# A change to a kernel

A Trainium2 kernel in raw Bass. Each change is traced through the code before it is run; then its result is given, and at the end why.

## The inputs

From the reference program:

~~~python
kernel_name = 'mk_gps_d1_gnn_r32_99d6c5'
~~~

The reference program's inputs, by name, type and shape:

~~~text
x: float32 [3125, 256]
src: int32 [53125]
dst: int32 [53125]
L0_gnn_W: float32 [256, 256]
L0_gnn_a_src: float32 [8, 32]
L0_gnn_a_dst: float32 [8, 32]
L0_mix_Wqkv: float32 [768, 256]
L0_mix_bqkv: float32 [768]
L0_mix_Wproj: float32 [256, 256]
L0_mix_bproj: float32 [256]
L0_mix_temperature: float32 [1, 8, 1, 1]
L0_ffn_W1: float32 [256, 1024]
L0_ffn_b1: float32 [1024]
L0_ffn_Wg: float32 [1024, 8]
L0_ffn_bg: float32 [8]
L0_ffn_Wd: float32 [8, 1024, 256]
L0_ffn_bd: float32 [8, 256]
~~~

## The kernel

This version passes the check below. Parts that the changes do not touch are left out, as marked.

~~~python
import concourse.bass as bass
from concourse import mybir
from contextlib import ExitStack
F32, BF16, I32 = mybir.dt.float32, mybir.dt.bfloat16, mybir.dt.int32
ALU, ACT, AX = mybir.AluOpType, mybir.ActivationFunctionType, mybir.AxisListType
ds = bass.ds
N, C, H, D = 3125, 256, 8, 32
P, T = 125, 25
E = 2 * 25000 + N
EP = 128
ET = -(-E // EP)
SLOTS = 8
# ... lines 13 to 15 left out
XW = C + H
ROW = 3 * XW
NACC = N + EP
HID, NE = 1024, 8
ST = (N + NE * 127) // 128
HROW = HID + C
# ... lines 22 to 26 left out
SCALE = float(D) ** 0.25
PRE = 8
class Stage:
    def __init__(self, sem, pre=PRE):
        self.sem, self.pre = sem, pre
# ... lines 32 to 35 left out
def build(nc, x, src, dst, dst0, W, a_src, WqkvT, bqkv, WprojT, bproj, temp, W1, b1, Wg, bg, Wd, bd, out,
          table, hidden):
    with ExitStack() as ctx:
# ... lines 39 to 56 left out
        def over(a, parts, off, dims):
            return bass.AP(a.tensor, a.offset + off, [[a.ap[0][0], parts], *dims])
        def at(a, t, lo=0, hi=None):
            hi = a.shape[-1] if hi is None else hi
            return a[:, ds(t, 1), lo:hi].rearrange("p o c -> p (o c)")
        ident = sb("ident", [128, 128])
        W_sb, slot_i, slot_hi, slot_lo, order_f, order_i, order_p = region(
            [("W_sb", [128, 2, XW], F32)],
# ... lines 65 to 77 left out
        dloc_set = sb("dloc_set", [128, ET])
        dloc_tile = sb("dloc_tile", [128, ET])
        span = sb("span", [128, 1])
        span_all = sb("span_all", [128, 1])
        span_i = sb("span_i", [128, 1], I32)
# ... lines 83 to 90 left out
        normeps = sb("normeps", [P, 2 * H])
# ... lines 92 to 105 left out
        hmax = sb("hmax", [P, H])
        hmaxall = sb("hmaxall", [P, H])
# ... lines 108 to 111 left out
        raw_all, kkx0, qkv, ss, ss2, nrm, rcp, rn, mixo = region(
            [("raw_all", [P, T, XW], F32)],
# ... lines 114 to 116 left out
        (tb_all, acc, wsum, hp, h0, h1, hT, dxn, dxs, gl,
         lg_all, ex, r_a, r_b, r_c, r_d, r_e, r_f, r_g, r_h, ev32, is_lo, is_hi, spread, hs0, hs1, hs2, hs3) = region(
            [("tb_all", [P, T, ROW], BF16)],
            [("acc", [128, 2, NACC], F32), ("wsum", [128, NACC], F32)],
            [("hp", [P, 2, HID], F32), ("h0", [P, HID], F32), ("h1", [P, HID], F32), ("hT", [128, 8, P], F32),
             ("dxn", [P, 2, C], F32), ("dxs", [128, 2, 2, P], F32), ("gl", [128, P], F32),
             ("lg_all", [P, T, NE], F32), ("ex", [P, T, NE], F32), ("r_a", [P, T, NE], F32), ("r_b", [P, T, NE], F32),
# ... lines 124 to 127 left out
        (xnT_all, W1_sb, b1_bc, bd_bc, TQ, nn, rnn, yT) = region(
            [("xnT_all", [128, 2, N], F32)],
            [("W1_sb", [128, 2, HID], F32), ("b1_bc", [P, HID], F32), ("bd_bc", [128, NE * C], F32),
# ... lines 131 to 156 left out
        hb = [h0, h1]
# ... lines 158 to 160 left out
        B = [bank(f"bank{i}") for i in range(8)]
        psG = [B[0], B[1]]
        psN = [B[5], B[6]]
        psH = [3, 0]
        names = []
        def sem(name):
            names.append(name)
            return ctx.enter_context(nc.semaphore(name))
        stages = []
        def stage(name, pre=PRE):
            s = Stage(sem(name), pre)
            stages.append(s)
# ... lines 173 to 179 stand in the diff
        hs_in = [sem(f"hs_in{b}") for b in range(4)]
        out_done = [sem(f"out_done{b}") for b in range(4)]
        dve_chain, pool_chain, kx_ready, kx_turned, r_shifted, r_chosen, r_counts, r_spread, r_ordered = (sem(s) for s in (
            "dve_chain", "pool_chain", "kx_ready", "kx_turned", "r_shifted", "r_chosen", "r_counts", "r_spread", "r_ordered"))
        consts, routed, acc_clear = sem("consts"), sem("routed"), sem("acc_clear")
        waited = {k: sem(f"waited_{k}") for k in ("act", "dve", "pool", "pe")}
        (a_xn, a_tr, a_xs, a_xnT, a_mm, a_raw, a_y, a_hi, a_r1, a_mid, a_lo) = (stage(s) for s in (
            "a_xn", "a_tr", "a_xs", "a_xnT", "a_mm", "a_raw", "a_y", "a_hi", "a_r1", "a_mid", "a_lo"))
        g_idx, g_oh, g_mm, g_acc = (stage(s) for s in ("g_idx", "g_oh", "g_mm", "g_acc"))
        g_do, g_dist = stage("g_do"), stage("g_dist")
        r_idx, r_oh, r_acc = stage("r_idx"), stage("r_oh"), stage("r_acc")
        r_mm = stage("r_mm", 12)
        (k_xs, k_mm, k_qkv, k_sq, k_ss, k_mx, k_nrm, k_rc, k_rn, k_kn, k_kkv, k_kc, k_acc) = (
            stage(s) for s in ("k_xs", "k_mm", "k_qkv", "k_sq", "k_ss", "k_mx", "k_nrm", "k_rc", "k_rn", "k_kn", "k_kkv",
                               "k_kc", "k_acc"))
        (q_qd, q_t, q_qq, q_s, q_qT, q_f0, q_f, q_p, q_T, q_tq, q_nr, q_nn, q_rn, q_yev, q_pm, q_mo) = (
            stage(s) for s in ("q_qd", "q_t", "q_qq", "q_s", "q_qT", "q_f0", "q_f", "q_p", "q_T", "q_tq", "q_nr", "q_nn",
                               "q_rn", "q_yev", "q_pm", "q_mo"))
# ... lines 198 to 207 stand in the diff
                body(i * 2 + 1, 1, i)
            body(T - 1, 0, T // 2)
        def skewed(e, front, back):
            front(0, 0, 0)
            with e.Fori(0, T // 2) as i:
                front(i * 2 + 1, 1, i)
                back(i * 2, 0, i)
                front(i * 2 + 2, 0, i + 1)
                back(i * 2 + 1, 1, i)
            back(T - 1, 0, T // 2)
        def pipeline(e, count, unroll, *bodies):
            lead = max(l for _, l in bodies)
# ... lines 220 to 239 left out
        def if_spread(e):
            return e.If(e.value_load(span_i[0:1, 0:1], min_val=0, max_val=N) > WIN - 1)
        def row_bc(a, n, parts):
            return bass.AP(a.tensor, a.offset, [[0, parts], [1, n]])
        block = ctx.enter_context(nc.Block())
        @block.sync
        def _(sp):
# ... lines 247 to 252 left out
            for s in stages:
                sp.sem_inc(s.sem, s.pre)
# ... lines 255 to 264 left out
            def table_out(t, b, i):
                sp.wait_ge(a_lo.sem, a_lo.done(t))
                sp.dma_start(table[ds(t * P, P), :], at(tb_all, t)).then_inc(tab_out, 16)
# ... lines 268 to 270 left out
            for c in range(5):
                sp.dma_start(mixo[:, 5 * c:5 * c + 5, :],
                             hidden[5 * c * P:5 * (c + 1) * P, HID:HROW].rearrange("(t p) c -> p t c", p=P)).then_inc(xb_in, 16)
            sp.wait_ge(k_mm.sem, k_mm.done(T - 1))
            sp.wait_ge(consts, 1)
            sp.dma_start(Wg_sb[:, :, 0:NE], Wg.rearrange("(k p) e -> p k e", p=128)).then_inc(late_in, 16)
            sp.dma_start(W1_sb[:, :, :], W1.rearrange("(k p) n -> p k n", p=128)).then_inc(late_in, 16)
            sp.dma_start(b1_bc[:, :], row_bc(b1, HID, P)).then_inc(late_in, 16)
            sp.dma_start(bd_bc[:, :], row_bc(bd, NE * C, 128)).then_inc(late_in, 16)
            sp.wait_ge(g_final, 1)
            sp.wait_ge(q_mo.sem, q_mo.done(T - 1))
            for e in range(NE):
                sp.dma_start(Wd_sb[:, :, e * C:(e + 1) * C], Wd[e].rearrange("(k p) c -> p k c", p=128)).then_inc(wd_in, 16)
            def x1_store(t, b, i):
                sp.wait_ge(c_x1.sem, c_x1.done(t))
                sp.dma_start(hidden[ds(t * P, P), HID:HROW], at(mixo, t)).then_inc(x1_out, 16)
# ... lines 287 to 294 stand in the diff
            sp.wait_ge(tab_out, 16 * T)
            def out_stored(s, b, i):
                sp.wait_ge(out_done[b], i * 16 + 16)
                sp.sem_inc(e_scd.sem, 1)
            pipeline(sp, ST, 4, (out_stored, 0))
        @block.gpsimd
        def _(pool):
            n = [0]
            def link(ins):
                n[0] += 1
                ins.then_inc(pool_chain, 1)
                pool.wait_ge(pool_chain, n[0])
            def gate():
                pool.sem_inc(waited["pool"], 1)
# ... lines 309 to 319 left out
            link(pool.memset(headmask[:, :], 0.0))
            for hq in range(4):
                link(pool.memset(headmask[D * hq:D * hq + D, D * hq:D * hq + D], 1.0))
            link(pool.tensor_copy(blockones[:, :], headmask[:, :]))
            link(pool.memset(rones[:, :], 1.0))
            link(pool.affine_select(out=rtri[:, :], in_=rones[:, :], compare_op=ALU.is_gt, fill=0.0, base=0,
                                    pattern=[[1, P]], channel_multiplier=-1))
            link(pool.memset(Wg_sb[:, :, :], 0.0))
            link(pool.memset(Mdiag[:, :, :], 0.0))
            pool.memset(Mlin[:, :, :], 0.0).then_inc(consts, 1)
            def keep_xnT(t, b, i):
                pool.wait_ge(a_xs.sem, a_xs.done(t))
# ... lines 332 to 339 stand in the diff
                pool.tensor_tensor(x_all[:, 5 * c:5 * c + 5, :], x_all[:, 5 * c:5 * c + 5, :],
                                   over(bproj_bc[:, :], P, 0, [[0, 5], [1, C]]), ALU.add).then_inc(xb_made, 1)
# ... lines 342 to 349 stand in the diff
            def gather(u, b, i):
                pool.wait_ge(g_mm.sem, g_mm.ago(u, 2))
                gate()
                pool.tensor_copy(iidx[:, b, :], src_sb[:, ds(u * SLOTS, SLOTS)]).then_inc(g_idx.sem, 1)
                pool.wait_ge(g_idx.sem, g_idx.done(u))
                gate()
                for j in range(SLOTS):
                    pool.indirect_dma_start(out=rows[:, b, j, :], out_offset=None, in_=table,
                                            in_offset=bass.IndirectOffsetOnAxis(ap=iidx[:, b, j:j + 1], axis=0)
                                            ).then_inc(rows_in[b], 16)
            pipeline(pool, SETS, 2, (gather, 0))
            def regather(u, b, i):
                pool.wait_ge(r_mm.sem, u * SLOTS + (r_mm.pre - SLOTS))
                gate()
                pool.tensor_copy(iidx[:, b, :], src_sb[:, ds(u * SLOTS, SLOTS)]).then_inc(r_idx.sem, 1)
                pool.wait_ge(r_idx.sem, r_idx.done(u))
                gate()
                for j in range(SLOTS):
# ... lines 368 to 374 stand in the diff
            pool.wait_ge(d_hout.sem, d_hout.done(T - 1))
            pool.wait_ge(x1_out, 16 * T)
            pool.wait_ge(routed, 1)
            def fetch(s, b, i):
                pool.wait_ge(e_o.sem, e_o.ago(s, 4))
                pool.wait_ge(e_scd.sem, e_scd.ago(s, 8))
                gate()
                pool.tensor_copy(ix[:, b:b + 1], order_i[:, ds(s, 1)]).then_inc(e_ix.sem, 1)
                pool.wait_ge(e_ix.sem, e_ix.done(s))
                gate()
                pool.indirect_dma_start(out=hsb[b % 4][:, :], out_offset=None, in_=hidden,
                                        in_offset=bass.IndirectOffsetOnAxis(ap=ix[:, b:b + 1], axis=0),
                                        bounds_check=N - 1, oob_is_err=False).then_inc(hs_in[b % 4], 16)
            def put(s, b, i):
                pool.wait_ge(e_o.sem, e_o.done(s))
                gate()
                pool.indirect_dma_start(out=out, out_offset=bass.IndirectOffsetOnAxis(ap=ix[:, b:b + 1], axis=0),
# ... lines 392 to 395 left out
        def _(act):
            def gate():
                act.sem_inc(waited["act"], 1)
            act.wait_ge(stats_v, 1)
            act.activation(rstd[:, :], var[:, :], ACT.Sqrt).then_inc(stats_s, 1)
            def keep(t, b, i):
                act.wait_ge(a_tr.sem, a_tr.done(t))
                act.wait_ge(a_mm.sem, a_mm.ago(t, 2))
                act.wait_ge(a_xnT.sem, a_xnT.ago(t, 2))
                act.activation(xs[:, b, :, :], over(B[2 + b][:, :], 128, 0, [[P, 2], [1, P]]), ACT.Copy).then_inc(a_xs.sem, 1)
            def raw(t, b, i):
                act.wait_ge(a_mm.sem, a_mm.done(t))
# ... lines 408 to 415 stand in the diff
                act.activation(at(tb_all, t, 0, C), yw[:, b, :], ACT.Copy).then_inc(a_hi.sem, 1)
            def part_mid(t, b, i):
                act.wait_ge(a_r1.sem, a_r1.done(t))
                gate()
                act.activation(at(tb_all, t, C, 2 * C), y1[:, b, :], ACT.Copy).then_inc(a_mid.sem, 1)
            pipeline(act, T, 4, (part_hi, 1), (part_mid, 0))
            def k_stage(t, b, i):
                act.wait_ge(k_mm.sem, k_mm.ago(t, 2))
                gate()
                act.activation(kxs[:, b, :, :], xnT_all[:, :, ds(t * P, P)], ACT.Copy).then_inc(k_xs.sem, 1)
            def k_norm(t, b, i):
                act.wait_ge(k_qkv.sem, k_qkv.done(t))
# ... lines 428 to 433 left out
                act.wait_ge(k_kn.sem, k_kn.done(t))
                act.wait_ge(k_acc.sem, k_acc.ago(t, 2))
                act.activation(kkx[b][:, :, KW:KW + D], kd[:, :, 0:D], ACT.Copy)
                act.activation(over(kc[:, b, :], P, 0, [[D, H], [1, D]]), kd[:, :, 0:D], ACT.Copy).then_inc(k_kc.sem, 1)
            def k_onehot(u, b, i):
                act.wait_ge(g_mm.sem, g_mm.ago(u, 2))
                act.wait_ge(g_oh.sem, g_oh.ago(u, 1))
                gate()
                act.activation(doff[:, :], dloc_set[:, ds(u * SLOTS, SLOTS)], ACT.Copy).then_inc(g_do.sem, 1)
                act.wait_ge(g_do.sem, g_do.done(u))
                for j in range(SLOTS):
                    ins = act.activation(onehot[:, b, j, 0:WIN], iota_bf[:, 0:WIN], ACT.Abs, bias=doff[:, j:j + 1], scale=-1.0)
# ... lines 446 to 452 stand in the diff
            act.wait_ge(a_xnT.sem, a_xnT.done(T - 1))
            def clear_sums(t, b, i):
                if isinstance(t, int) and t == 0:
# ... lines 456 to 462 stand in the diff
                gate()
                act.activation(qd[:, :, 0:D], over(at(q_all, t), P, 0, [[D, H], [1, D]]), ACT.Copy)
                act.activation(qd[:, :, D:48], over(at(q_all, t), P, 0, [[D, H], [1, 16]]), ACT.Copy)
                act.activation(qs[:, :], at(q_all, t), ACT.Copy).then_inc(q_qd.sem, 1)
            def q_turned(t, b, i):
                act.wait_ge(q_t.sem, q_t.done(t))
                act.wait_ge(q_p.sem, q_p.ago(t * 2, 3))
                act.wait_ge(q_tq.sem, q_tq.ago(t, 2))
                act.activation(qT[:, b, :, :], over(B[7][:, :], 128, 0, [[P, 2], [1, P]]), ACT.Copy).then_inc(q_qT.sem, 1)
                act.activation(F0[:, b, :, :], over(B[7][:, :], 128, 0, [[P, 2], [1, P]]), ACT.Square).then_inc(q_f0.sem, 1)
            def q_pairs(h):
                def evacuate(t, b, i):
# ... lines 475 to 483 left out
            def c_stage(t, b, i):
                act.wait_ge(c_mm.sem, c_mm.ago(t, 2))
                gate()
                act.activation(c_w[:, b, :], wsum[:, ds(t * P, P)], ACT.Copy)
                act.activation(c_acc[:, b, :, :], acc[:, :, ds(t * P, P)], ACT.Copy).then_inc(c_in1.sem, 1)
            pipeline(act, T, 2, (c_stage, 0))
            act.wait_ge(stats_v, 2)
            act.activation(rstd[:, :], var[:, :], ACT.Sqrt).then_inc(stats_s, 1)
# ... lines 492 to 495 left out
            def d_gelu(t, b, i):
                act.wait_ge(d_hout.sem, d_hout.ago(t, 2))
                act.wait_ge(d_ht.sem, d_ht.ago(t * 2, 3))
                for hf in range(2):
                    act.wait_ge(d_hb.sem, d_hb.done(t * 2 + hf))
                    act.activation(hb[b][:, 512 * hf:512 * hf + 512], hp[:, b, 512 * hf:512 * hf + 512],
                                   ACT.Gelu).then_inc(d_ge.sem, 1)
            def d_evac(t, b, i):
                act.wait_ge(d_ht.sem, d_ht.done(t * 2 + 1))
                act.wait_ge(d_lm.sem, d_lm.ago(t, 1))
                act.activation(hT[:, 4:8, :], over(B[6][:, :], 128, 0, [[P, 4], [1, P]]), ACT.Copy).then_inc(d_e1.sem, 1)
            def d_partial(t, b, i):
                act.wait_ge(d_lm.sem, d_lm.done(t))
                act.wait_ge(d_ls.sem, d_ls.ago(t, 1))
# ... lines 510 to 516 stand in the diff
                act.activation(hsT[:, b, 1, :], B[5 + 2 * b][:, :], ACT.Copy).then_inc(e_e1.sem, 1)
            pipeline(act, ST, 2, (e_evac, 0))
        @block.vector
        def _(dve):
            n = [0]
            def link(ins):
                n[0] += 1
                ins.then_inc(dve_chain, 1)
                dve.wait_ge(dve_chain, n[0])
            def gate():
                dve.sem_inc(waited["dve"], 1)
            def layer_norm_stats(k):
                def col(c):
# ... lines 530 to 532 left out
                link(dve.tensor_tensor(delta[:, :], col(1), col(4), ALU.subtract))
# ... lines 534 to 536 left out
                dve.tensor_scalar(var[:, :], var[:, :], LN_EPS, None, ALU.add).then_inc(stats_v, 1)
                dve.wait_ge(stats_s, k)
                link(dve.reciprocal(delta[:, :], rstd[:, :]))
                link(dve.tensor_copy(rstd[:, :], delta[:, :]))
                link(dve.scalar_tensor_tensor(nmr[:, :], mean[:, :], -0.5, rstd[:, :], ALU.mult, ALU.mult))
            def row_stats(c):
                dve.wait_ge(x_in[c], 16)
                for t in range(5 * c, 5 * c + 5):
                    dve.bn_stats(st_all[:, t, :], x_all[:, t, :])
            for c in range(3):
                row_stats(c)
            dve.wait_ge(w_in, 32)
            link(dve.tensor_tensor(wa_prod[:, :, :], W_sb[:, :, 0:C], over(asrc_bc[:, :], 128, 0, [[0, 2], [1, C]]), ALU.mult))
            for k in range(2):
                link(dve.tensor_reduce(W_sb[:, k, C:XW], over(wa_prod[:, :, :], 128, k * C, [[D, H], [1, D]]), AX.X, ALU.add))
            for c in range(3, 5):
# ... lines 553 to 559 stand in the diff
                                  ALU.mult, ALU.add).then_inc(a_xn.sem, 1)
            pairs(dve, normalise)
            dve.wait_ge(e_in, 64)
# ... lines 563 to 575 stand in the diff
            link(dve.tensor_copy(wp[1], w1[:, :, :]))
            link(dve.tensor_tensor(wp[2], w1[:, :, :], wp[1], ALU.subtract))
            def weigh(t, b, i):
                dve.wait_ge(a_hi.sem, a_hi.ago(t, 4))
                dve.wait_ge(a_r1.sem, a_r1.ago(t, 4))
                dve.tensor_tensor(over(yw[:, b, :], P, 0, [[D, H], [1, D]]),
                                  over(at(raw_all, t), P, 0, [[D, H], [1, D]]),
                                  over(at(raw_all, t), P, C, [[1, H], [0, D]]), ALU.mult).then_inc(a_y.sem, 1)
            def rest(t, b, i):
                dve.wait_ge(a_hi.sem, a_hi.done(t))
                dve.wait_ge(a_lo.sem, a_lo.ago(t, 4))
                dve.tensor_tensor(y1[:, b, :], yw[:, b, :], at(tb_all, t, 0, C), ALU.subtract).then_inc(a_r1.sem, 1)
            def low(t, b, i):
                dve.wait_ge(a_mid.sem, a_mid.done(t))
                dve.tensor_tensor(at(tb_all, t, 2 * C, 3 * C), y1[:, b, :], at(tb_all, t, C, 2 * C),
                                  ALU.subtract).then_inc(a_lo.sem, 1)
            pipeline(dve, T, 4, (weigh, 3), (rest, 2), (low, 0))
            dve.wait_ge(consts, 1)
            dve.tensor_reduce(partsum[:, :], over(ident[:, :], 128, 8, [[1, NE], [32, 4], [8, 3]]), AX.XY, ALU.add)
            dve.tensor_reduce(gatesum[:, :], over(ident[:, :], 128, 0, [[1, NE], [32, 4]]), AX.X, ALU.add)
            def g_onehot(u, b, i):
                dve.wait_ge(g_mm.sem, g_mm.ago(u, 2))
                dve.tensor_tensor(onehot[:, b, :, 0:WIN], over(iota_bf[:, :], 128, 0, [[0, SLOTS], [1, WIN]]),
                                  over(dloc_set[:, ds(u * SLOTS, SLOTS)], 128, 0, [[1, SLOTS], [0, WIN]]),
                                  ALU.is_equal).then_inc(g_oh.sem, 1)
            def g_add(u, b, i):
                first = dve.value_load(base_row[0:1, ds(u * SLOTS, 1)], min_val=0, max_val=N - 1)
                dve.wait_ge(g_mm.sem, g_mm.done(u))
                dve.wait_ge(g_acc.sem, g_acc.ago(u, 1))
                dve.tensor_tensor(acc[:, :, ds(first, WIN)], acc[:, :, ds(first, WIN)],
# ... lines 606 to 613 stand in the diff
            link(dve.memset(normfac[:, H:], SCALE))
# ... lines 615 to 621 stand in the diff
                    dve.memset(acc[:, :, :], 0.0).then_inc(acc_clear, 1)
                    dve.wait_ge(acc_clear, 2)
            def k_bias(t, b, i):
                dve.wait_ge(k_mm.sem, k_mm.done(t))
                dve.wait_ge(k_acc.sem, k_acc.ago(t, 2))
                dve.tensor_tensor(qkv[:, b, 0:512], B[2][0:P, :], bqkv_bc[:, 0:512], ALU.add)
                dve.tensor_tensor(qkv[:, b, 512:768], B[3][0:P, 0:C], bqkv_bc[:, 512:768], ALU.add).then_inc(k_qkv.sem, 1)
            def k_sums(t, b, i):
                dve.wait_ge(k_sq.sem, k_sq.done(t))
                dve.wait_ge(k_mx.sem, k_mx.ago(t, 1))
                dve.tensor_reduce(ss[:, :], sq[:, :].rearrange("p (a d) -> p a d", d=D), AX.X, ALU.add).then_inc(k_ss.sem, 1)
                dve.wait_ge(k_ss.sem, k_ss.done(t))
                dve.wait_ge(k_nrm.sem, k_nrm.ago(t, 1))
                dve.tensor_tensor(ss2[:, :], ss[:, :], normeps[:, :], ALU.max).then_inc(k_mx.sem, 1)
# ... lines 636 to 659 left out
            for g in range(2):
# ... lines 661 to 663 left out
                    srcA = over(accA[:, :], 128, dd * D, [[D, nd], [1, D]]) if dd < 16 else over(accC[:, :], 128, 66 * g, [[D, 1], [1, D]])
                    ins = dve.tensor_scalar(KV[:, g, dd:dd + nd, :], srcA, f, None, ALU.mult)
                ins.then_inc(kx_ready, 1)
                dve.tensor_scalar(KL[:, g, 0, :], accC[:, 66 * g + D:66 * g + 2 * D], SCALE ** 2 / N, None, ALU.mult)
                dve.tensor_scalar(vsum[:, g:g + 1], accC[:, 66 * g + 2 * D:66 * g + 2 * D + 1], SCALE ** 4 / N, None, ALU.mult)
                dve.tensor_scalar(ksum[:, g:g + 1], accC[:, 132 + 129 * g + 128:132 + 129 * g + 129], SCALE ** 2 / N, None, ALU.mult)
                link(dve.scalar_tensor_tensor(Mgram[:, g, :], accC[:, 132 + 129 * g:132 + 129 * g + 128], 0.5 / N,
                                              headmask[:, :], ALU.mult, ALU.mult))
                dve.transpose(KL[:, g, 2, :], KV[:, g, 0, :])
                link(dve.transpose(KL[:, g, 1, :], KL[:, g, 0, :]))
                for M, k in ((Mdiag, 2), (Mlin, 1)):
                    dve.tensor_tensor(over(M[:, g, :], 128, 0, [[D, 4], [1, D]]), over(KL[:, g, k, :], 128, 0, [[0, 4], [1, D]]),
                                      over(headmask[:, :], 128, 0, [[D, 4], [1, D]]), ALU.mult)
# ... lines 677 to 683 stand in the diff
                for g in range(2):
                    ins = dve.scalar_tensor_tensor(TQ[:, g, :], B[4][:, g * P:(g + 1) * P], ksum[:, g:g + 1],
                                                   qT[:, b, g, :], ALU.add, ALU.mult)
                ins.then_inc(q_tq.sem, 1)
            def q_features(hf):
                def multiply(t, b, i):
                    dve.wait_ge(q_qd.sem, q_qd.done(t))
                    dve.wait_ge(q_s.sem, q_s.ago(t * 8 + 4 * hf, 5))
                    dve.tensor_tensor(over(qq[:, :, :], P, 4 * hf * 16 * D, [[16 * D, 4], [D, 16], [1, D]]),
                                      over(qd[:, :, :], P, 4 * hf * 48, [[48, 4], [0, 16], [1, D]]),
                                      over(qd[:, :, :], P, 4 * hf * 48 + 1, [[48, 4], [1, 16], [1, D]]), ALU.mult).then_inc(q_qq.sem, 1)
                return multiply
            def q_divide(t, b, i):
                dve.wait_ge(q_nr.sem, q_nr.done(t))
                dve.wait_ge(q_rn.sem, q_rn.ago(t, 1))
                dve.tensor_scalar(nn[:, :, :], over(B[4][:, :], 128, 2 * P, [[P, 2], [1, P]]), SCALE ** 4, None,
# ... lines 700 to 718 left out
                     (beside_q(g_onehot), 2), (q_numerators, 1), (q_features(1), 2))
            def redo_onehot(m, j, i):
                dve.wait_ge(r_mm.sem, r_mm.ago(m, 4))
                dve.tensor_scalar(onehot[:, 0, j, :], iota_bf[:, :], dloc_tile[:, ds(m, 1)], None, ALU.is_equal).then_inc(r_oh.sem, 1)
            def redo_add(m, j, i):
                first = dve.value_load(base_row[0:1, ds(m, 1)], min_val=0, max_val=N - 1)
                dve.wait_ge(r_mm.sem, r_mm.done(m))
                dve.wait_ge(r_acc.sem, r_acc.ago(m, 1))
                dve.tensor_tensor(acc[:, :, ds(first, EP)], acc[:, :, ds(first, EP)],
                                  over(psG[j % 2][:, :], 128, 0, [[EP, 2], [1, EP]]), ALU.add)
                dve.tensor_tensor(wsum[0:32, ds(first, EP)], wsum[0:32, ds(first, EP)], psG[j % 2][0:32, 2 * EP:3 * EP],
                                  ALU.add).then_inc(r_acc.sem, 1)
# ... lines 731 to 738 stand in the diff
            def c_guard(t, b, i):
                dve.wait_ge(c_mm.sem, c_mm.done(t))
                dve.tensor_scalar(c_den[:, b, :], B[2 + b][0:P, C:C + H], 1e-16, None, ALU.add).then_inc(c_dn.sem, 1)
            def c_invert(t, b, i):
                dve.wait_ge(c_dn.sem, c_dn.done(t))
                dve.reciprocal(c_rcp[:, b, :], c_den[:, b, :]).then_inc(c_rc.sem, 1)
            def c_quotient(t, b, i):
                dve.wait_ge(c_rc.sem, c_rc.done(t))
                dve.tensor_tensor(over(c_out[:, b % 2, :], P, 0, [[D, H], [1, D]]), over(B[2 + b][:, :], P, 0, [[D, H], [1, D]]),
                                  over(c_rcp[:, b, :], P, 0, [[1, H], [0, D]]), ALU.mult).then_inc(c_q.sem, 1)
            def c_residual(t, b, i):
                dve.wait_ge(c_q.sem, c_q.done(t))
# ... lines 751 to 760 left out
            def d_norm(t, b, i):
                dve.wait_ge(d_tr.sem, d_tr.ago(t, 2))
                dve.tensor_scalar(dxn[:, b, :], at(mixo, t), rstd[:, ds(t, 1)], nmr[:, ds(t, 1)],
# ... lines 764 to 768 left out
                    dve.tensor_tensor(hp[:, b, 512 * hf:512 * hf + 512], B[psH[b] + hf][0:P, :],
                                      b1_bc[:, 512 * hf:512 * hf + 512], ALU.add).then_inc(d_hb.sem, 1)
                return add
            def d_evac(t, b, i):
                dve.wait_ge(d_ht.sem, d_ht.done(t * 2))
                dve.wait_ge(d_lm.sem, d_lm.ago(t, 1))
                dve.tensor_copy(hT[:, 0:4, :], over(B[5][:, :], 128, 0, [[P, 4], [1, P]])).then_inc(d_e0.sem, 1)
            def d_logits(t, b, i):
                dve.wait_ge(d_ls.sem, d_ls.done(t))
                dve.tensor_tensor(at(lg_all, t), B[7][0:P, P:P + NE], bg_bc[:, :], ALU.add).then_inc(d_lg.sem, 1)
            pipeline(dve, T, 2, (d_norm, 5), (d_bias(0), 3), (d_logits, 0), (d_bias(1), 3), (d_evac, 2))
            dve.wait_ge(d_lg.sem, d_lg.done(T - 1))
# ... lines 781 to 787 stand in the diff
            link(dve.tensor_tensor(r_b[:, :, :], r_a[:, :, :], over(iota8[:, :], P, 0, [[0, T], [1, NE]]), ALU.add))
            link(dve.tensor_reduce(r_e[:, :], r_b[:, :, :], AX.X, ALU.min))
            link(dve.tensor_tensor(r_a[:, :, :], r_b[:, :, :], over(r_e[:, :], P, 0, [[1, T], [0, NE]]), ALU.is_equal))
            dve.sem_inc(r_chosen, 1)
            dve.wait_ge(r_counts, 1)
            link(dve.tensor_copy(r_c[:, :, :], over(B[3][:, :], P, 0, [[1, NE], [NE, T]])))
            for e in range(NE):
                link(dve.tensor_tensor_scan(r_d[:, e, :], rones[:, 0:T], r_c[:, e, :], 0.0, ALU.mult, ALU.add))
            link(dve.tensor_scalar(r_g[:, :], over(r_d[:, :, :], P, T - 1, [[T, NE]]), 127.0, None, ALU.add))
            link(dve.tensor_scalar(r_g[:, :], r_g[:, :], 7, 7, ALU.arith_shift_right, ALU.arith_shift_left))
            link(dve.tensor_copy(r_f[:, :], r_g[:, :]))
            link(dve.tensor_tensor_scan(r_h[:, :], rones[:, 0:NE], r_f[:, :], 0.0, ALU.mult, ALU.add))
            link(dve.tensor_tensor(r_f[:, :], r_h[:, :], r_f[:, :], ALU.subtract))
            link(dve.tensor_tensor(r_c[:, :, :], r_d[:, :, :], r_c[:, :, :], ALU.subtract))
# ... lines 802 to 804 left out
            link(dve.tensor_tensor(r_b[:, :, :], r_b[:, :, :], r_a[:, :, :], ALU.mult))
            link(dve.tensor_reduce(r_e[:, :], r_b[:, :, :], AX.X, ALU.add))
# ... lines 807 to 820 left out
            link(dve.tensor_reduce(rexp[:, :], ev32[:, :, :], AX.X, ALU.add))
# ... lines 822 to 827 left out
            dve.sem_inc(routed, 1)
            def e_evac(s, b, i):
                dve.wait_ge(e_tr.sem, e_tr.done(s * 2))
                dve.wait_ge(e_mm.sem, e_mm.ago(s, 2))
                dve.tensor_copy(hsT[:, b % 2, 0, :], B[4 + 2 * (b % 2)][:, :]).then_inc(e_e0.sem, 1)
            def e_out(s, b, i):
                col = dve.value_load(experts_i[0:1, ds(s, 1)], min_val=0, max_val=(NE - 1) * C)
                dve.wait_ge(e_mm.sem, e_mm.done(s))
                dve.wait_ge(e_o.sem, e_o.ago(s, 1))
                dve.tensor_tensor(t1[:, :], B[2 + b % 2][:, 0:C], bd_bc[:, ds(col, C)], ALU.add).then_inc(e_t1.sem, 1)
                dve.wait_ge(e_scd.sem, e_scd.ago(s, 2))
                dve.wait_ge(e_t1.sem, e_t1.done(s))
                dve.scalar_tensor_tensor(so[:, b % 2, :], t1[:, :], order_p[:, ds(s, 1)], hsb[b][:, HID:HROW],
                                         ALU.mult, ALU.add).then_inc(e_o.sem, 1)
            pipeline(dve, ST, 4, (e_evac, 1), (e_out, 0))
# ... lines 843 to 849 stand in the diff
                for k in range(2):
                    ins = pe.transpose(B[2 + b][:, k * P:(k + 1) * P], xn[:, b, 128 * k:128 * k + 128], ident[0:P, 0:P])
                ins.then_inc(a_tr.sem, 1)
            def a_back(t, b, i):
                pe.wait_ge(a_xs.sem, a_xs.done(t))
                pe.wait_ge(a_raw.sem, a_raw.ago(t, 2))
                for k in range(2):
                    ins = pe.matmul(B[4 + b][0:P, 0:XW], xs[:, b, k, :], W_sb[:, k, :], start=(k == 0), stop=(k == 1))
                ins.then_inc(a_mm.sem, 1)
            skewed(pe, a_front, a_back)
            def g_part(u, b, i, part):
                if part == 0:
# ... lines 862 to 869 left out
                                      stop=(j == SLOTS - 1 and low == 2), skip_group_check=True)
                for j in range(2 * part, 2 * part + 2):
                    q = j % 4
                    ins = pe.matmul(psG[b][32 * q:32 * q + 32, 2 * EP:2 * EP + WIN], rows[:, b, j, 3 * C - 8:ROW],
                                    onehot[:, b, j, 0:WIN], start=False, stop=(j >= 4), skip_group_check=True)
                if part == 3:
                    ins.then_inc(g_mm.sem, 1)
            def g_set(u, b, i):
                for part in range(4):
                    g_part(u, b, i, part)
            pe.wait_ge(consts, 1)
            pe.wait_ge(a_raw.sem, a_raw.done(T - 1))
# ... lines 882 to 888 stand in the diff
                for k in range(2):
                    pe.matmul(B[2][0:P, :], kxs[:, b, k, :], WqkvT_sb[:, k, 0:512], start=(k == 0), stop=(k == 1))
                for k in range(2):
                    ins = pe.matmul(B[3][0:P, 0:C], kxs[:, b, k, :], WqkvT_sb[:, k, 512:768], start=(k == 0), stop=(k == 1))
                ins.then_inc(k_mm.sem, 1)
            def k_back(t, b, i):
                v = qkv[:, b, 2 * C:3 * C]
                pe.wait_ge(k_kkv.sem, k_kkv.done(t))
                pe.wait_ge(k_kc.sem, k_kc.done(t))
                for g in range(2):
                    for hq in range(4):
                        h = 4 * g + hq
# ... lines 901 to 907 left out
                for g in range(2):
                    kn = kc[:, b, 128 * g:128 * g + 128]
                    pe.matmul(B[6][:, 132 + 129 * g:132 + 129 * g + 128], kn, kn, start=False, stop=False, skip_group_check=True)
                    ins = pe.matmul(B[6][:, 132 + 129 * g + 128:132 + 129 * g + 129], kn, kkx[b][:, 0, 576:577],
                                    start=False, stop=False, skip_group_check=True)
                ins.then_inc(k_acc.sem, 1)
            pipeline(pe, T, 2, (k_back, 0), (k_front, 2), (g_set, 1))
            for g in range(2):
                pe.wait_ge(kx_ready, 1 + g)
                for G in range(4):
                    ins = pe.transpose(B[2 + g][:, 128 * G:128 * G + 128], over(KV[:, g, :, :], 128, (4 * G + 1) * D, [[1, 128]]),
                                       ident[:, :])
# ... lines 920 to 926 stand in the diff
                pe.wait_ge(q_f0.sem, q_f0.ago(t, 1))
                for g in range(2):
                    ins = pe.transpose(B[7][:, g * P:(g + 1) * P], qs[:, 128 * g:128 * g + 128], ident[0:P, 0:P])
                ins.then_inc(q_t.sem, 1)
            def q_products(t, b, g):
                pe.wait_ge(q_f.sem, q_f.done(t * 8 + 4 * g + 3))
                for G in range(4):
                    for hq in range(4):
                        ins = pe.matmul(psN[b][D * hq:D * hq + D, g * P:(g + 1) * P], Mpair[:, g, G, D * hq:D * hq + D],
                                        F[g][:, hq, G, :], start=False, stop=(G == 3), skip_group_check=True)
                ins.then_inc(q_p.sem, 1)
            BESIDE = (1, 3, 4, 6)
# ... lines 939 to 1016 left out
            def d_turn_hidden(t, b, i):
                for hf in range(2):
                    pe.wait_ge(d_ge.sem, d_ge.done(t * 2 + hf))
                    pe.wait_ge((d_e0, d_e1)[hf].sem, d_e0.ago(t, 1))
                    for k in range(4):
                        ins = pe.transpose(B[5 + hf][:, k * P:(k + 1) * P], hb[b][:, 512 * hf + 128 * k:512 * hf + 128 * k + 128], ident[0:P, 0:P])
# ... lines 1023 to 1037 left out
            pe.matmul(B[2][0:P, 0:T * NE], rtri[:, :], r_a[:, :, :].rearrange("p t e -> p (t e)"), start=True, stop=True)
            pe.matmul(B[3][0:P, 0:T * NE], rones[:, :], r_a[:, :, :].rearrange("p t e -> p (t e)"), start=True, stop=True).then_inc(r_counts, 1)
# ... lines 1040 to 1053 left out
            def e_product(s, b, i):
                col = pe.value_load(experts_i[0:1, ds(s, 1)], min_val=0, max_val=(NE - 1) * C)
# ... lines 1056 to 1058 left out
                for k in range(8):
                    ins = pe.matmul(B[2 + b % 2][:, 0:C], hsT[:, b % 2, k // 4, 128 * (k % 4):128 * (k % 4) + 128], Wd_sb[:, k, ds(col, C)],
# ... lines 1061 to 1063 left out
def kernel(**inputs):
# ... lines 1065 to 1087 left out
    args.append(nc.dram_tensor("hidden", (N, HROW), _mybir.dt.float32, kind="Internal").ap())
# ... lines 1089 to 1091 left out
~~~

## The check

Each version is built for the chip and then run in the instruction-level simulator with its race detector on. The run must end, and the outputs must be finite and agree with the reference within bounds. A version can fail by a data race, a semaphore race, a deadlock, NaN or inf, wrong values, a read of memory that it has not written, or a refusal by the build. The simulator fills memory that was never written with NaN and refuses most reads of bytes that still belong to an earlier tile.

## Change 1, to the kernel above

~~~diff
--- before.py
+++ after.py
@@ -173,7 +173,7 @@
             return s
         w_in, e_in, c_in, late_in, wd_in = (sem(s) for s in ("w_in", "e_in", "c_in", "late_in", "wd_in"))
         x_in = [sem(f"x_in{c}") for c in range(5)]
-        tab_out, x1_out, h_dma = (sem(s) for s in ("tab_out", "x1_out", "h_dma"))
+        tab_out, x1_out, hidden_out = (sem(s) for s in ("tab_out", "x1_out", "hidden_out"))
         rows_in = [sem("rows_in0"), sem("rows_in1")]
         redo_in = [sem("redo_in0"), sem("redo_in1")]
         xb_out, xb_in, xb_made, g_final = sem("xb_out"), sem("xb_in"), sem("xb_made"), sem("g_final")
@@ -198,10 +198,13 @@
         (c_in1, c_mm, c_dn, c_rc, c_q, c_x1) = (stage(s) for s in ("c_in1", "c_mm", "c_dn", "c_rc", "c_q", "c_x1"))
         (d_xn, d_tr, d_xs, d_mm, d_hb, d_ge, d_hout, d_ht, d_e0, d_e1, d_lm, d_gl, d_ls, d_lg) = (stage(s) for s in (
             "d_xn", "d_tr", "d_xs", "d_mm", "d_hb", "d_ge", "d_hout", "d_ht", "d_e0", "d_e1", "d_lm", "d_gl", "d_ls", "d_lg"))
-        p_idx = stage("p_idx")
         (e_ix, e_tr, e_e0, e_e1, e_mm, e_t1, e_o, e_scd) = (stage(s) for s in (
             "e_ix", "e_tr", "e_e0", "e_e1", "e_mm", "e_t1", "e_o", "e_scd"))
-        stats_v, stats_s, big_v, big_s, big_p = (sem(s) for s in ("stats_v", "stats_s", "big_v", "big_s", "big_p"))
+        stats_v, stats_s = sem("stats_v"), sem("stats_s")
+        weights_exp, logits_exp = sem("weights_exp"), sem("logits_exp")
+        (head_cols, spans, span_max, span_int, hmax_tile, hmax_all, a_shifted, kkx_ones, matrices, sums_cleared) = (
+            sem(s) for s in ("head_cols", "spans", "span_max", "span_int", "hmax_tile", "hmax_all", "a_shifted",
+                             "kkx_ones", "matrices", "sums_cleared"))
         def pairs(e, body):
             with e.Fori(0, T // 2) as i:
                 body(i * 2, 0, i)
@@ -287,8 +290,8 @@
             pairs(sp, x1_store)
             def h_store(t, b, i):
                 sp.wait_ge(d_ge.sem, d_ge.done(t * 2 + 1))
-                sp.dma_start(hidden[ds(t * P, P), 0:HID], hb[b][:, :]).then_inc(h_dma, 16)
-                sp.wait_ge(h_dma, t * 16 + 16)
+                sp.dma_start(hidden[ds(t * P, P), 0:HID], hb[b][:, :]).then_inc(hidden_out, 16)
+                sp.wait_ge(hidden_out, t * 16 + 16)
                 sp.sem_inc(d_hout.sem, 1)
             pairs(sp, h_store)
             sp.wait_ge(x1_out, 16 * T)
@@ -332,8 +335,8 @@
                 gate()
                 pool.tensor_copy(xnT_all[:, :, ds(t * P, P)], xs[:, b, :, :]).then_inc(a_xnT.sem, 1)
             pairs(pool, keep_xnT)
-            pool.wait_ge(big_v, 3)
-            pool.partition_all_reduce(hmaxall[:, :], hmax[:, :], P, bass.bass_isa.ReduceOp.max).then_inc(big_p, 1)
+            pool.wait_ge(hmax_tile, 1)
+            pool.partition_all_reduce(hmaxall[:, :], hmax[:, :], P, bass.bass_isa.ReduceOp.max).then_inc(hmax_all, 1)
             pool.wait_ge(c_in, 96)
             pool.wait_ge(a_xn.sem, a_xn.done(T - 1))
             for c in range(5):
@@ -342,8 +345,8 @@
                 pool.wait_ge(xb_made, c + 1)
                 pool.dma_start(hidden[5 * c * P:5 * (c + 1) * P, HID:HROW].rearrange("(t p) c -> p t c", p=P),
                                x_all[:, 5 * c:5 * c + 5, :]).then_inc(xb_out, 16)
-            pool.wait_ge(big_v, 2)
-            pool.partition_all_reduce(span_all[:, :], span[:, :], 128, bass.bass_isa.ReduceOp.max).then_inc(big_p, 1)
+            pool.wait_ge(spans, 1)
+            pool.partition_all_reduce(span_all[:, :], span[:, :], 128, bass.bass_isa.ReduceOp.max).then_inc(span_max, 1)
             pool.wait_ge(tab_out, 16 * T)
             pool.wait_ge(e_in, 64)
             pool.wait_ge(xb_out, 80)
@@ -368,7 +371,7 @@
                     pool.indirect_dma_start(out=rows[:, b, j, :], out_offset=None, in_=table,
                                             in_offset=bass.IndirectOffsetOnAxis(ap=iidx[:, b, j:j + 1], axis=0)
                                             ).then_inc(redo_in[b], 16)
-            pool.wait_ge(big_v, 5)
+            pool.wait_ge(span_int, 1)
             with if_spread(pool):
                 pool.wait_ge(g_mm.sem, g_mm.done(SETS - 1))
                 pipeline(pool, SETS, 2, (regather, 0))
@@ -408,8 +411,8 @@
                 gate()
                 act.activation(at(raw_all, t), B[4 + b][0:P, 0:XW], ACT.Copy).then_inc(a_raw.sem, 1)
             skewed(act, keep, raw)
-            act.wait_ge(big_v, 4)
-            act.activation(raw_all[:, :, C:XW], raw_all[:, :, C:XW], ACT.Exp).then_inc(big_s, 1)
+            act.wait_ge(a_shifted, 1)
+            act.activation(raw_all[:, :, C:XW], raw_all[:, :, C:XW], ACT.Exp).then_inc(weights_exp, 1)
             def part_hi(t, b, i):
                 act.wait_ge(a_y.sem, a_y.done(t))
                 gate()
@@ -446,7 +449,7 @@
                 ins.then_inc(g_dist.sem, 1)
                 act.wait_ge(g_dist.sem, g_dist.done(u))
                 act.activation(onehot[:, b, :, 0:WIN], onehot[:, b, :, 0:WIN], ACT.Relu, bias=1.0, scale=-1.0).then_inc(g_oh.sem, 1)
-            act.wait_ge(big_v, 2)
+            act.wait_ge(spans, 1)
             act.wait_ge(consts, 1)
             act.wait_ge(a_lo.sem, a_lo.done(T - 1))
             act.wait_ge(xb_out, 80)
@@ -456,7 +459,7 @@
                     act.wait_ge(tab_out, 16 * T)
                     act.activation(wsum[:, :], over(iota_bf[:, :], 128, 0, [[0, NACC]]), ACT.Copy, scale=0.0).then_inc(acc_clear, 1)
             pipeline(act, T, 2, (k_stage, 3), (k_norm, 1), (clear_sums, 1), (k_keep, 1), (k_onehot, 2))
-            act.wait_ge(big_v, 7)
+            act.wait_ge(matrices, 1)
             def q_copy(t, b, i):
                 act.wait_ge(q_t.sem, q_t.ago(t, 1))
                 act.wait_ge(q_qq.sem, q_qq.ago(t * 2, 1))
@@ -510,7 +513,7 @@
                 act.activation(gl[:, :], B[7][:, 0:P], ACT.Copy).then_inc(d_gl.sem, 1)
             pipeline(act, T, 2, (d_partial, 0), (d_keep, 4), (d_gelu, 3), (d_evac, 2))
             act.wait_ge(r_shifted, 1)
-            act.activation(ex[:, :, :], r_a[:, :, :], ACT.Exp).then_inc(big_s, 1)
+            act.activation(ex[:, :, :], r_a[:, :, :], ACT.Exp).then_inc(logits_exp, 1)
             def e_evac(s, b, i):
                 act.wait_ge(e_tr.sem, e_tr.done(s * 2 + 1))
                 act.wait_ge(e_mm.sem, e_mm.ago(s, 2))
@@ -553,7 +556,7 @@
                 row_stats(c)
             link(dve.memset(normeps[:, H:], 1e-24))
             layer_norm_stats(1)
-            dve.memset(normeps[:, 0:H], (1e-12 / SCALE) ** 2).then_inc(big_v, 1)
+            dve.memset(normeps[:, 0:H], (1e-12 / SCALE) ** 2).then_inc(head_cols, 1)
             def normalise(t, b, i):
                 dve.wait_ge(a_tr.sem, a_tr.ago(t, 2))
                 dve.tensor_scalar(xn[:, b, :], at(x_all, t), rstd[:, ds(t, 1)], nmr[:, ds(t, 1)],
@@ -563,13 +566,13 @@
             link(dve.tensor_tensor(dloc_tile[:, :], waste[:, :], baseb[:, :], ALU.subtract))
             link(dve.tensor_tensor(dloc_set[:, :], waste[:, :], over(baseb[:, :], 128, 0, [[SLOTS, SETS], [0, SLOTS]]),
                                    ALU.subtract))
-            dve.tensor_reduce(span[:, :], dloc_set[:, :], AX.X, ALU.max).then_inc(big_v, 1)
+            dve.tensor_reduce(span[:, :], dloc_set[:, :], AX.X, ALU.max).then_inc(spans, 1)
             dve.wait_ge(a_raw.sem, a_raw.done(T - 1))
-            dve.tensor_reduce(hmax[:, :], raw_all[:, :, C:XW].rearrange("p t h -> p h t"), AX.X, ALU.max).then_inc(big_v, 1)
-            dve.wait_ge(big_p, 1)
+            dve.tensor_reduce(hmax[:, :], raw_all[:, :, C:XW].rearrange("p t h -> p h t"), AX.X, ALU.max).then_inc(hmax_tile, 1)
+            dve.wait_ge(hmax_all, 1)
             dve.tensor_tensor(raw_all[:, :, C:XW], raw_all[:, :, C:XW], over(hmaxall[:, :], P, 0, [[0, T], [1, H]]),
-                              ALU.subtract).then_inc(big_v, 1)
-            dve.wait_ge(big_s, 1)
+                              ALU.subtract).then_inc(a_shifted, 1)
+            dve.wait_ge(weights_exp, 1)
             w0, wp = raw_all[:, :, C:XW], [tb_all[:, :, 3 * C + H * k:3 * C + H * k + H] for k in range(3)]
             link(dve.tensor_copy(wp[0], w0))
             link(dve.tensor_tensor(w1[:, :, :], w0, wp[0], ALU.subtract))
@@ -606,8 +609,8 @@
                                   over(psG[b][:, :], 128, 0, [[EP, 2], [1, WIN]]), ALU.add)
                 dve.tensor_tensor(wsum[:, ds(first, WIN)], wsum[:, ds(first, WIN)], psG[b][:, 2 * EP:2 * EP + WIN],
                                   ALU.add).then_inc(g_acc.sem, 1)
-            dve.wait_ge(big_p, 2)
-            dve.tensor_copy(span_i[:, :], span_all[:, :]).then_inc(big_v, 1)
+            dve.wait_ge(span_max, 1)
+            dve.tensor_copy(span_i[:, :], span_all[:, :]).then_inc(span_int, 1)
             dve.wait_ge(c_in, 96)
             dve.wait_ge(xb_out, 80)
             link(dve.tensor_scalar(normfac[:, 0:H], temp_bc[:, :], SCALE, None, ALU.mult))
@@ -615,7 +618,7 @@
             dve.wait_ge(a_lo.sem, a_lo.done(T - 1))
             for b in range(2):
                 link(dve.memset(kkx[b][:, :, KW + D:KROW], 1.0))
-            dve.sem_inc(big_v, 1)
+            dve.sem_inc(kkx_ones, 1)
             def clear_sums(t, b, i):
                 if isinstance(t, int) and t == 0:
                     dve.wait_ge(tab_out, 16 * T)
@@ -677,7 +680,7 @@
             for g in range(2):
                 dve.wait_ge(kx_turned, g + 1)
                 link(dve.tensor_copy(Mpair[:, g, :, :], over(B[2 + g][:, :], 128, 0, [[128, 4], [1, 128]])))
-            dve.sem_inc(big_v, 1)
+            dve.sem_inc(matrices, 1)
             def q_weigh(t, b, i):
                 dve.wait_ge(q_T.sem, q_T.done(t))
                 dve.wait_ge(q_nr.sem, q_nr.ago(t, 1))
@@ -731,8 +734,8 @@
             dve.wait_ge(g_acc.sem, g_acc.done(SETS - 1))
             with if_spread(dve):
                 dve.memset(acc[:, :, :], 0.0)
-                dve.memset(wsum[:, :], 0.0).then_inc(big_v, 1)
-                dve.wait_ge(big_v, 8)
+                dve.memset(wsum[:, :], 0.0).then_inc(sums_cleared, 1)
+                dve.wait_ge(sums_cleared, 1)
                 pipeline(dve, ET, 4, (redo_onehot, 2), (redo_add, 0))
                 dve.wait_ge(r_acc.sem, r_acc.done(ET - 1))
             dve.sem_inc(g_final, 1)
@@ -781,7 +784,7 @@
             link(dve.tensor_reduce(r_e[:, :], lg_all[:, :, :], AX.X, ALU.max))
             link(dve.tensor_tensor(r_a[:, :, :], lg_all[:, :, :], over(r_e[:, :], P, 0, [[1, T], [0, NE]]), ALU.subtract))
             dve.sem_inc(r_shifted, 1)
-            dve.wait_ge(big_s, 2)
+            dve.wait_ge(logits_exp, 1)
             link(dve.tensor_reduce(r_e[:, :], ex[:, :, :], AX.X, ALU.add))
             link(dve.reciprocal(prob[:, :], r_e[:, :]))
             link(dve.tensor_scalar(r_a[:, :, :], ex[:, :, :], 1.0, -8.0, ALU.is_ge, ALU.mult))
@@ -843,7 +846,7 @@
         @block.tensor
         def _(pe):
             pe.wait_ge(pool_chain, 2)
-            pe.wait_ge(big_v, 1)
+            pe.wait_ge(head_cols, 1)
             def a_front(t, b, i):
                 pe.wait_ge(a_xn.sem, a_xn.done(t))
                 pe.wait_ge(a_xs.sem, a_xs.ago(t, 2))
@@ -882,7 +885,7 @@
             for bnk in (4, 5, 6):
                 pe.matmul(B[bnk][:, :], Mdiag[:, 0, :], over(Mdiag[:, :, :], 128, 0, [[0, 4], [1, 128]]), start=True, stop=True)
             pe.wait_ge(c_in, 96)
-            pe.wait_ge(big_v, 6)
+            pe.wait_ge(kkx_ones, 1)
             def k_front(t, b, i):
                 pe.wait_ge(k_xs.sem, k_xs.done(t))
                 pe.wait_ge(k_qkv.sem, k_qkv.ago(t, 1))
@@ -920,7 +923,7 @@
                 ins.then_inc(kx_turned, 1)
                 u = BETWEEN[g]
                 g_set(u, u % 2, u // 2)
-            pe.wait_ge(big_v, 7)
+            pe.wait_ge(matrices, 1)
             def q_turn(t, b, i):
                 pe.wait_ge(q_qd.sem, q_qd.done(t))
                 pe.wait_ge(q_mo.sem, q_mo.ago(t, 2))
~~~

### Trace

1. The hunks, in diff order.
 - `h_dma` becomes `hidden_out`.
 - Stage `p_idx` is dropped. `big_v`, `big_s` and `big_p` are dropped; `weights_exp`, `logits_exp` and ten named semaphores are added.
 - SP `h_store`: increment and wait are renamed.
 - Pool: `big_v>=3` becomes `hmax_tile>=1`, and the reduce into `hmaxall` increments `hmax_all`.
 - Pool: `big_v>=2` becomes `spans>=1`, and the reduce into `span_all` increments `span_max`.
 - Pool: `big_v>=5` becomes `span_int>=1`.
 - ACT: `big_v>=4` becomes `a_shifted>=1`, incrementing `weights_exp`; `big_v>=2` becomes `spans>=1`; `big_v>=7` becomes `matrices>=1`; the second Exp increments `logits_exp`.
 - DVE: eight `big_v` increments are renamed; its waits on `big_p` 1 and 2, `big_s` 1 and 2 and `big_v` 8 are renamed.
 - PE: waits on `big_v` 1, 6 and 7 become `head_cols`, `kkx_ones` and `matrices`, each at 1.
 No buffer, bank, shape or index changes.

2. The old `big_v` values, by walking the DVE block: 1 is `dve.memset(normeps[:, 0:H], ...)`; 2 is `tensor_reduce(span...)`; 3 is `tensor_reduce(hmax...)`; 4 is the subtract into `raw_all`; 5 is `tensor_copy(span_i, span_all)`; 6 is `sem_inc` after the `kkx` memsets; 7 is `sem_inc` after `Mpair`; 8 is the `wsum` memset inside `if_spread(dve)`. The new names in the same order are `head_cols`, `spans`, `hmax_tile`, `a_shifted`, `span_int`, `kkx_ones`, `matrices`, `sums_cleared`. Each old threshold k is replaced by the name of increment k: 3→`hmax_tile`, 2→`spans`, 5→`span_int`, 4→`a_shifted`, 7→`matrices`, 1→`head_cols`, 6→`kkx_ones`, 8→`sums_cleared`. None is crossed, and each new semaphore has exactly one increment of 1 and every wait is for 1.

3. `big_p` and `big_s`. On Pool the `hmaxall` reduce is issued first (old 1) and `span_all` second (old 2). DVE waited 1 before the subtract that reads `hmaxall` and 2 before `tensor_copy(span_i, span_all)`; now `hmax_all` and `span_max`. On ACT the first Exp writes `raw_all[:, :, C:XW]` (old 1), the second writes `ex` (old 2). DVE waits `weights_exp` before copying `w0` and `logits_exp` before reducing `ex`. All four match. Can the two Pool reduces confuse a waiter now? Their counts are separate, so no.

4. Deadlock around the early exchange: DVE posts `spans`, then `hmax_tile`, then waits `hmax_all`. Pool waits `hmax_tile`, reduces, waits `c_in`, `a_xn` and its additions, then `spans`, already 1. DVE subtracts, posts `a_shifted`; ACT takes it after `skewed(act, keep, raw)` and posts `weights_exp`. DVE then runs the table pipeline and waits `span_max`. Pool reaches that reduce with no wait on a later DVE item in printed lines. The cycle structure is unchanged.

5. A cumulative count gave more than its own event: `big_v>=6` or `>=7` needed increment 5, the write of `span_i`. Does an engine that reads `span_i` in `if_spread` now lack an order? Pool has its own `span_int>=1`. DVE's `if_spread(dve)` comes after many links and after `g_acc.done(SETS - 1)`. PE's use is among the left-out lines, but PE passes `kkx_ones` and `matrices` first. DVE runs `tensor_copy(span_i...)`, then `link(tensor_scalar(normfac...))` and the linked `kkx` memsets, and only then `sem_inc(kkx_ones)`. Each link waits on the completion of a later DVE instruction. The Trainium skill's PSUM page calls the VectorE queue strict FIFO, and its VectorE page has the next op start only after the pipe empties, so a later completion covers the copy. The kernel depends on the same order in `k_bias`, where the first write of `qkv` has no increment and the second posts `k_qkv`. The order therefore survives.

6. The same question for the other waits that lost implied terms. ACT on `matrices`: needs `Mpair`-time state, and the final link of `Mpair` completes before `sem_inc`, covering all earlier DVE work. ACT on `a_shifted`: the subtract is later than the `span` and `hmax` reduces. Pool on `hmax_tile`: reads only `hmax`. Pool on `spans`: reads `span`, written by that very instruction. PE on `kkx_ones`: `kkx[b][:, :, KW + D:KROW]` is written by linked memsets before the post. PE on `head_cols`: same memset as before.

7. Is any plain `sem_inc` firing before engine work ends? The Trainium skill's PSUM page warns that a sequencer instruction waits only for dispatch. Both `sem_inc(kkx_ones)` and `sem_inc(matrices)` follow a `link`, whose `wait_ge(dve_chain, n[0])` holds the sequencer until completion. Closed.

8. `sums_cleared` sits inside the runtime If. If `span_i <= WIN-1`, neither increment nor wait runs. If taken, the `acc` memset, then the `wsum` memset post 1 and DVE waits 1. No other printed wait names it. Closed on both branches.

9. `hidden_out`: for t = 0, 1, 12, 24 the wait is `t*16+16` = 16, 32, 208, 400, each after its own DMA; one DMA is in flight at a time. The shape is the same. `d_hout` follows.

10. `p_idx` removed: it was a `Stage` with initial increment 8 from SP's loop over `stages`. No printed line waits on it or increments it. The SP loop now posts one fewer; no other stage is affected. Lines left out could hold an old name, but they cannot be judged here.

11. Semaphore count: before this region 5+5+3+4+4+8+9+3+4 = 45; stages a 11, g 6, r 4, k 13, q 16, c 6, d 14, e 8 give 78, total 123. New tail 2+2+10 = 14, giving 137 against 129 before (p_idx, two stats, three big). The Trainium skill gives 256 per NeuronCore, so eight more fit even with some reserved.

12. Weighing: every wait maps to its own producer, and no data path moved. The riskiest access is PE's value load of `span_i`, which no longer has the copy's increment in its own count; it is closed by the `link` on the `kkx` memsets ahead of `dve.sem_inc(kkx_ones, 1)`. The residual risk is a leftover old name in an unseen line. The forecast is that the version passes.

Verdict before the run: it passes the check (chance of passing: 95 in 100).

### Result

The version passed the check.

## Why change 1 passed

A near version failed with a data race:

~~~text
RaceCondition: Single-core race (core 0)
READ(ex) without proper synchronization with prior op WRITE(ex) which is Activation instruction #980, but this READ is only synchronized with Activation instructions through #979.
Prior Instruction I-1770 : ACT Activation wait:S[r_shifted]>=1 out=[dt.float32@ex_set:[[200, 125], [1, 200]]] in=[dt.float32@r_a_set:[[200, 125], [1, 200]], 0, 1, 0] func=ActivationFunctionType.Exp  update:S[logits_exp]++1
Current Instruction I-3388 : DVE TensorReduce wait:S[weights_exp]>=1 out=[dt.float32@r_e_set:[[25, 125], [1, 25]]] in=[dt.float32@ex_set:[[200, 125], [8, 25], [1, 8]]] op=AluOpType.add axis=AxisListType.X  update:S[dve_chain]++1
~~~

From that version to this one:

~~~diff
--- before.py
+++ after.py
@@ -785,5 +785,5 @@
             link(dve.tensor_tensor(r_a[:, :, :], lg_all[:, :, :], over(r_e[:, :], P, 0, [[1, T], [0, NE]]), ALU.subtract))
             dve.sem_inc(r_shifted, 1)
-            dve.wait_ge(weights_exp, 1)
+            dve.wait_ge(logits_exp, 1)
             link(dve.tensor_reduce(r_e[:, :], ex[:, :, :], AX.X, ALU.add))
             link(dve.reciprocal(prob[:, :], r_e[:, :]))
~~~

One cumulative count, `big_s`, used to tell two Exp results apart by its values 1 and 2. It is now two semaphores, each incremented once, so each wait depends on its name alone.

The place where the near version broke is the routing softmax. ACT waits `r_shifted`, writes `ex` and posts `logits_exp`. DVE must see that post before `tensor_reduce(r_e[:, :], ex[:, :, :], ...)`, and `dve.wait_ge(logits_exp, 1)` gives this.

The near version waited `weights_exp` there. That semaphore was already 1 from the early Exp on `raw_all`, which DVE itself had waited for before `tensor_copy(wp[0], w0)`. The wait therefore held nothing. The message shows it: the Exp with `update:S[logits_exp]++1` is Activation instruction #980, while the DVE read with `wait:S[weights_exp]>=1` is synchronized only through #979. The single differing line closes that gap.

The deciding rule comes from the code and the message: a wait orders a read only if its count cannot be met before the producer has finished. Here `logits_exp` is met only by the increment of the Exp that writes `ex`. The other `big_v` and `big_p` thresholds map to their own increments in the same way.

The trace in hindsight. The forecast was right. Step 3 decided it: it paired `logits_exp` with `ex` and `weights_exp` with `w0`, the pair that the near version crossed.

Step 5 is false in "has the next op start only after the pipe empties". The VectorE page calls the DRAIN "not a data-visibility fence" and adds that a next op that is not held starts earlier. The PSUM page's strict FIFO and the simulator pass do not prove that visibility on a chip; not run.

Steps 5 and 12 treat a PE read of `span_i` that stands in left-out lines. Step 10's doubt about a leftover old name is settled by the pass. The recounts hold: 45 and 78 make 123, then 137 against 129.

To carry over. When a cumulative semaphore is split into named one-shot semaphores, pair each wait with an increment that cannot be met before the instruction that writes what is read next has finished. A name whose only post the waiting engine has already waited for makes the wait empty.
